# A change to a kernel

A Trainium2 kernel in raw Bass. Each change is traced through the code before it is run; then its result is given, and at the end why.

## The inputs

From the reference program:

~~~python
kernel_name = 'mk_seq_postln_d1_jaxref_r4_f3922a'
_drawn_inputs = setup_inputs
def setup_inputs(seed: int=0):
    np.random.seed(seed)
    _w = jnp.asarray
    def _L0_attn_setup():
        import jax, jax.numpy as jnp
        import numpy as np
        B, SEQ, EMBED, HEADS = (1, 1024, 1024, 16)
        HEAD_DIM = EMBED // HEADS
        ROT = 64
        MASKED_BIAS = -1000000000.0
        def _rotate_every_two(x):
            x1 = x[..., ::2]
            x2 = x[..., 1::2]
            return jnp.stack((-x2, x1), axis=-1).reshape(x.shape)
        def _apply_rope(x, sin, cos):
            sin = jnp.repeat(sin, 2, axis=-1)[None, :, None, :]
            cos = jnp.repeat(cos, 2, axis=-1)[None, :, None, :]
            return x * cos + _rotate_every_two(x) * sin
        key = jax.random.key(seed)
        ks = jax.random.split(key, 5)
        s = 0.02
        return {'hidden_states': jax.random.normal(ks[0], (B, SEQ, EMBED), jnp.float32), 'w_q': jax.random.normal(ks[1], (EMBED, EMBED), jnp.float32) * s, 'w_k': jax.random.normal(ks[2], (EMBED, EMBED), jnp.float32) * s, 'w_v': jax.random.normal(ks[3], (EMBED, EMBED), jnp.float32) * s, 'w_out': jax.random.normal(ks[4], (EMBED, EMBED), jnp.float32) * s}
    _L0_attn_in = _L0_attn_setup()
    def _L0_ffn_setup():
        import jax, jax.numpy as jnp
        import numpy as np
        key = jax.random.key(seed)
        k1, k2, k3 = jax.random.split(key, 3)
        B, S, D_in, D_out = (4, 512, 1024, 1024)
        x = jax.random.normal(k1, (B, S, D_in), dtype=jnp.float32)
        weight = jax.random.randint(k2, (D_out, D_in), -32, 32, dtype=jnp.int32).astype(jnp.int8)
        scales = (jax.random.uniform(k3, (D_out,), dtype=jnp.float32) * 0.002 + 0.0005).astype(jnp.float16)
        return {'x': x, 'weight': weight, 'scales': scales}
    _L0_ffn_in = _L0_ffn_setup()
    _d = {'L0_attn_hidden_states': _L0_attn_in['hidden_states'], 'L0_attn_w_q': _L0_attn_in['w_q'], 'L0_attn_w_k': _L0_attn_in['w_k'], 'L0_attn_w_v': _L0_attn_in['w_v'], 'L0_attn_w_out': _L0_attn_in['w_out'], 'L0_ffn_weight': _L0_ffn_in['weight'], 'L0_ffn_scales': _L0_ffn_in['scales']}
    _x0 = _d['L0_attn_hidden_states']
    _d['L0_attn_hidden_states'] = jax.random.normal(jax.random.fold_in(jax.random.key(seed), 1), (4, 512, 1024), dtype=_x0.dtype)
    del _x0
    return _d
def setup_inputs(seed=0):
    import zlib
    import numpy as np
    out = dict(_drawn_inputs(seed))
    spreads = {}
    factors = {}
    for name, (base, spread) in spreads.items():
        noise = np.random.default_rng([zlib.crc32(name.encode()), seed]).standard_normal(out[name].shape)
        drawn = base * np.exp(spread * noise) if base else spread * noise
        out[name] = jnp.asarray(drawn.astype(out[name].dtype))
    for name, factor in factors.items():
        out[name] = (out[name] * factor).astype(out[name].dtype)
    return out
~~~

## The kernel

This version passes the check below. Parts that the changes do not touch are left out, as marked.

~~~python
from contextlib import ExitStack
import concourse.bass as bass
from concourse import mybir
F32 = mybir.dt.float32
F32R = mybir.dt.float32r
F16 = mybir.dt.float16
I8 = mybir.dt.int8
I32 = mybir.dt.int32
ACT = mybir.ActivationFunctionType
ALU = mybir.AluOpType
P = 128
BATCHES, SEQ, EMBED = 4, 512, 1024
HEADS, HEAD_DIM = 16, 64
GROUPS = 4
GROUP_HEADS = HEADS // GROUPS
TOK_TILES = SEQ // P
E_TILES = EMBED // P
TASKS = TOK_TILES * GROUP_HEADS
UNIT = 1024
G_UNITS, WO_UNITS, W8_UNITS, X_UNITS = 6, 8, 8, 4
HALF = EMBED // 2
SCALE = float(HEAD_DIM) ** -0.5
# ... lines 23 to 29 stand in the diff
        def sb(name, shape, dt=F32):
            return ctx.enter_context(nc.sbuf_tensor(name, shape, dt))
        def pb(name):
            return ctx.enter_context(nc.psum_tensor(name, [P, 512], F32))
        def sem(name):
            return ctx.enter_context(nc.semaphore(name))
        x_raw = [sb(f"x_raw{i}", [P, UNIT]) for i in range(2)]
        w_raw = [sb(f"w_raw{i}", [P, UNIT]) for i in range(2)]
        w_hi = [sb(f"w_hi{i}", [P, UNIT], F32R) for i in range(4)]
        w_lo = [sb(f"w_lo{i}", [P, UNIT], F32R) for i in range(4)]
        x_hi = sb("x_hi", [P, E_TILES, SEQ], F32R)
        x_lo = sb("x_lo", [P, E_TILES, SEQ], F32R)
        ot_hi = sb("ot_hi", [P, TOK_TILES, E_TILES, P], F32R)
        ot_lo = sb("ot_lo", [P, TOK_TILES, E_TILES, P], F32R)
        w8_raw = sb("w8_raw", [P, W8_UNITS * UNIT // 4], I32)
        w8 = w8_raw[:, :].bitcast(I8).rearrange("p (u c) -> p u c", u=W8_UNITS)
        y = [sb(f"y{t}", [P, EMBED]) for t in range(TOK_TILES)]
        qk_hi = sb("qk_hi", [P, QKU, SEQ], F32R)
        qk_lo = sb("qk_lo", [P, QKU, SEQ], F32R)
        qk_raw = [sb(f"qk_raw{u}", [P, SEQ]) for u in range(QKU)]
        qk_swap = [sb(f"qk_swap{i}", [P, SEQ]) for i in range(2)]
# ... lines 51 to 70 stand in the diff
        rstd = sb("rstd", [P, TOK_TILES])
        minus_half = sb("minus_half", [P, 1])
        turn = sb("turn", [P, 2 + TOK_TILES])
# ... lines 74 to 81 stand in the diff
        stored = [sem(f"stored{t}") for t in range(TOK_TILES)]
        swapped = [sem(f"swapped{i}") for i in range(2)]
        tables_loaded = sem("tables_loaded")
        w8_loaded = sem("w8_loaded")
        consts_ready = sem("consts_ready")
        consts_step = sem("consts_step")
        scale_ready = sem("scale_ready")
        w_hi_ready, w_ready = sem("w_hi_ready"), sem("w_ready")
        x_hi_ready, x_ready = sem("x_hi_ready"), sem("x_ready")
        qk_done, v_done = sem("qk_done"), sem("v_done")
        qk_evacuated = sem("qk_evacuated")
        sin_mul, cos_mul, roped = sem("sin_mul"), sem("cos_mul"), sem("roped")
        qk_hi_ready, qk_ready = sem("qk_hi_ready"), sem("qk_ready")
# ... lines 95 to 102 stand in the diff
        rstd_ready, x1_done = sem("rstd_ready"), sem("x1_done")
        x1tt_done, x1t_hi_ready, x1t_ready = sem("x1tt_done"), sem("x1t_hi_ready"), sem("x1t_ready")
        w8_ready, w8_free, ffn_done = sem("w8_ready"), sem("w8_free"), sem("ffn_done")
        z_mul, z_added, z_done = sem("z_mul"), sem("z_added"), sem("z_done")
        block = ctx.enter_context(nc.Block())
# ... lines 108 to 115 stand in the diff
            return groups * G_UNITS + b * WO_UNITS
        G_SLOT = [0, 1, 0, 1, 2, 3]
        SPLIT_STEP = {2: 3, 3: 6, 4: 8, 5: 9}
        AHEAD_STEP = {0: 10, 1: 12}
# ... lines 120 to 132 left out
        @block.sync
        def _(sp):
            def load_w(row, pos, unit, wait=True):
                i = unit % 2
                if wait:
                    sp.wait_ge(w_ready, pos - 1)
                sp.wait_ge(consts_ready, 1)
                sp.dma_start(w_raw[i][:, :], w_units[row, :, :]).then_inc(w_loaded[i], 16)
            def load_x(b, x, wait=True):
                if wait:
                    sp.wait_ge(x_ready, b * X_UNITS + (x - 1))
                    sp.wait_ge(consts_ready, 1)
                sp.dma_start(x_raw[x % 2][:, :], x_units[b * X_UNITS + x, :, :]).then_inc(x_loaded[x % 2], 16)
            def load_rows(b, t):
                sp.dma_start(y[t][:, :], x_rows[b * TOK_TILES + t, :, :]).then_inc(y_loaded[t], 16)
            def prologue():
                g0 = (GROUPS - 1) * G_UNITS
                sp.dma_start(w_raw[0][:, :], w_units[g0, :, :]).then_inc(w_loaded[0], 16)
                for x in range(X_UNITS):
                    load_x(0, x, wait=x >= 2)
# ... lines 153 to 159 stand in the diff
                    load_w(k, G_UNITS + k, k)
                sp.dma_start(w8_raw[:, :], w8_units).then_inc(w8_loaded, 16)
                for t in range(TOK_TILES):
                    load_rows(0, t)
# ... lines 164 to 177 left out
            def tail(b, groups):
# ... lines 179 to 183 left out
                for t in range(TOK_TILES):
                    sp.wait_ge(z_done, b * TOK_TILES + (t + 1))
                    sp.wait_ge(consts_ready, 1)
                    sp.dma_start(out[b * TOK_TILES + t, :, :], y[t][:, :]).then_inc(stored[t], 16)
                if groups is not BATCHES * GROUPS:
                    for t in range(TOK_TILES):
                        sp.wait_ge(stored[t], b * 16 + 16)
                        sp.wait_ge(consts_ready, 1)
                        load_rows(b + 1, t)
            program(body, tail, prologue, sp)
            for t in range(TOK_TILES):
                sp.wait_ge(stored[t], BATCHES * 16)
        @block.gpsimd
        def _(pool):
            def split_lo(pos, loads, unit, slot):
                pool.wait_ge(w_hi_ready, pos + 1)
                nc.gpsimd.tensor_tensor(w_lo[slot][:, :], w_raw[unit % 2][:, :], f32(w_hi[slot][:, :]),
                                        ALU.subtract).then_inc(w_ready, 1)
            def rotate_sin(m, u):
                pool.wait_ge(swapped[u % 2], (m * 2 + u // 2 + 1) * 64)
                if isinstance(m, int) and m == 0 and u == 0:
                    pool.wait_ge(tables_loaded, 48)
                nc.gpsimd.tensor_tensor(qk_swap[u % 2][:, :], qk_swap[u % 2][:, :], sin_sb[:, :],
                                        ALU.mult).then_inc(sin_mul, 1)
            def group(m, tails, ahead_m, ahead):
                for s in range(STEPS + 2):
                    for k, at in SPLIT_STEP.items():
                        if at == s and m is not None:
# ... lines 212 to 215 left out
                    if s >= 5 and (s - 5) % 3 == 0 and (s - 5) // 3 < QKU and m is not None:
                        rotate_sin(m, (s - 5) // 3)
            def prologue():
                nc.gpsimd.memset(mask[:, :], 0.0).then_inc(consts_step, 1)
                nc.gpsimd.memset(ident[:, :], 0.0).then_inc(consts_step, 1)
                nc.gpsimd.memset(minus_half[:, :], -0.5).then_inc(consts_step, 1)
                pool.wait_ge(consts_step, 3)
                nc.gpsimd.affine_select(out=mask[:, SEQ - P:SEQ], in_=mask[:, SEQ - P:SEQ],
                                        compare_op=ALU.is_ge, fill=MASKED, base=0, pattern=[[-1, P]],
                                        channel_multiplier=1).then_inc(consts_step, 1)
# ... lines 226 to 232 stand in the diff
            def body(b, g, ahead, fill=True, new_x=False):
                n = b * GROUPS + g
                group(n + 1 if fill else None, b, n + 2, ahead)
            def tail(b, groups):
                for w in range(2, WO_UNITS):
                    split_lo(wo_pos(groups, b) + w, None, w, w % 4)
                def rsqrt(which, t):
                    pool.wait_ge(ve_done, b * 8 + (4 * which + t + 1))
                    nc.gpsimd.tensor_tensor(rstd[:, t:t + 1], var_eps[:, t:t + 1], minus_half[:, :],
# ... lines 242 to 246 left out
                if groups is not BATCHES * GROUPS:
                    for k in range(2):
                        pool.wait_ge(w8_free, b * 3 + (k + 1))
                        split_lo(wo_pos(groups, b) + WO_UNITS + k, None, k, k)
# ... lines 251 to 253 left out
        def _(act):
            def copy(dst, src):
                return nc.scalar.activation(dst, src, ACT.Copy)
            def split_hi(loads, unit, slot):
                act.wait_ge(w_loaded[unit % 2], (loads + 1) * 16)
                copy(w_hi[slot][:, :], w_raw[unit % 2][:, :]).then_inc(w_hi_ready, 1)
            def g_loads(m, tails, k):
                return m * (G_UNITS // 2) + tails * (WO_UNITS // 2) + k // 2
            def split_g(m, tails, k):
                if not (isinstance(m, int) and m == 0 and k in (0, 1, 4, 5)):
                    if k < 4:
                        act.wait_ge(qk_done, m * QKU + (k - 1))
                    else:
                        act.wait_ge(v_done, m * VU)
                split_hi(g_loads(m, tails, k), k, G_SLOT[k])
            def split_x(b, x):
                if not isinstance(b, int) or b > 0:
                    act.wait_ge(v_done, b * GROUPS * VU)
                act.wait_ge(x_loaded[x % 2], (b * 2 + x // 2 + 1) * 16)
                copy(x_hi[:, 2 * x:2 * x + 2, :], x_raw[x % 2][:, :].rearrange("p (e s) -> p e s", e=2))\
                    .then_inc(x_hi_ready, 1)
            def evacuate_qk(m, u):
                act.wait_ge(qk_done, m * QKU + (u + 1))
                if not (isinstance(m, int) and m == 0):
                    act.wait_ge(qk_ready, m * QKU + (u - QKU + 1))
                copy(qk_raw[u][:, :], u_ps[u % 2][:, :]).then_inc(qk_evacuated, 1)
            def swap_qk(m, u):
                act.wait_ge(qk_evacuated, m * QKU + (u + 1))
                if u >= 2 or not (isinstance(m, int) and m == 0):
                    act.wait_ge(roped, m * QKU + (u - 1))
# ... lines 284 to 286 left out
            def qk_round(m, u):
                act.wait_ge(roped, m * QKU + (u + 1))
                if not (isinstance(m, int) and m == 0):
                    act.wait_ge(s_done, m * TASKS)
                copy(qk_hi[:, u, :], qk_raw[u][:, :]).then_inc(qk_hi_ready, 1)
# ... lines 292 to 323 stand in the diff
                        split_x(b + 1, 2 * s)
# ... lines 325 to 338 stand in the diff
                        if at == s and m is not None:
                            split_g(m, tails, k)
                    for k, at in AHEAD_STEP.items():
                        if at == s and ahead == "group":
                            split_g(ahead_m, tails, k)
# ... lines 344 to 355 stand in the diff
                for x in range(X_UNITS):
                    split_x(0, x)
# ... lines 358 to 364 stand in the diff
            def tail(b, groups):
                for w in range(2, WO_UNITS):
                    if w < 4:
                        act.wait_ge(v_done, groups * VU)
                    elif w < 7:
                        act.wait_ge(wo_slot_free, b * 6 + (w - 3))
                    else:
                        act.wait_ge(op_done, b * 8 + 4)
                    split_hi(groups * (G_UNITS // 2) + b * (WO_UNITS // 2) + w // 2, w, w % 4)
                def int8_weights(f):
                    if f % 4 < 3:
                        act.wait_ge(wo_slot_free, b * 6 + (f % 4 + 4))
                    else:
                        act.wait_ge(op_done, b * 8 + 8)
                    act.wait_ge(w8_loaded, 16)
                    slot = w_hi[f] if f < 4 else w_lo[f - 4]
                    copy(slot[:, :], w8[:, f, :]).then_inc(w8_ready, 1)
# ... lines 382 to 388 stand in the diff
                x1t_round(0)
                for f in range(4, W8_UNITS):
                    int8_weights(f)
                for t in range(1, TOK_TILES):
                    x1t_round(t)
                if groups is not BATCHES * GROUPS:
                    for k in range(2):
                        act.wait_ge(ffn_done, b * 8 + 7)
                        split_hi(groups * (G_UNITS // 2) + (b + 1) * (WO_UNITS // 2) + k // 2, k, k)
            program(body, tail, prologue, act)
        @block.vector
        def _(dve):
            def x_low(b, x):
                dve.wait_ge(x_hi_ready, b * X_UNITS + (x + 1))
                nc.vector.tensor_tensor(x_lo[:, 2 * x:2 * x + 2, :],
                                        x_raw[x % 2][:, :].rearrange("p (e s) -> p e s", e=2),
                                        f32(x_hi[:, 2 * x:2 * x + 2, :]), ALU.subtract).then_inc(x_ready, 1)
            def rotate_cos(m, u):
                dve.wait_ge(swapped[u % 2], (m * 2 + u // 2 + 1) * 64)
                if isinstance(m, int) and m == 0 and u == 0:
                    dve.wait_ge(tables_loaded, 48)
                nc.vector.tensor_tensor(qk_raw[u][:, :], qk_raw[u][:, :], cos_sb[:, :], ALU.mult)\
                    .then_inc(cos_mul, 1)
            def rotate_add(m, u):
                dve.wait_ge(sin_mul, m * QKU + (u + 1))
                dve.wait_ge(cos_mul, m * QKU + (u + 1))
                nc.vector.tensor_tensor(qk_raw[u][:, :], qk_raw[u][:, :], qk_swap[u % 2][:, :], ALU.add)\
                    .then_inc(roped, 1)
            def qk_low(m, u):
                dve.wait_ge(qk_hi_ready, m * QKU + (u + 1))
                nc.vector.tensor_tensor(qk_lo[:, u, :], qk_raw[u][:, :], f32(qk_hi[:, u, :]), ALU.subtract)\
                    .then_inc(qk_ready, 1)
# ... lines 421 to 463 stand in the diff
                        x_low(b + 1, 2 * s)
                        x_low(b + 1, 2 * s + 1)
# ... lines 466 to 486 stand in the diff
                    x_low(0, x)
                group(None, 0, 0, 0, False)
            def body(b, g, ahead, fill=True, new_x=False):
                n = b * GROUPS + g
                group(n, b, g, n + 1 if fill else None, new_x)
            def tail(b, groups):
                def half_stats(t, h, seen):
                    nc.vector.bn_stats(stats[:, t, 6 * h:6 * h + 6], y[t][:, h * HALF:(h + 1) * HALF])\
                        .then_inc(stats_done, 1)
                def row_stats(which, t, stats_seen):
                    dve.wait_ge(stats_done, b * 16 + stats_seen)
                    nc.vector.memset(turn[:, 2 + t:3 + t], 0.0).then_inc(mv_done, 1)
                    nc.vector.bn_aggr(mean_var[:, t, :], stats[:, t, :]).then_inc(mv_done, 1)
                    dve.wait_ge(mv_done, b * 16 + 2 * (4 * which + t + 1))
                    nc.vector.tensor_scalar(var_eps[:, t:t + 1], mean_var[:, t, 1:2], EPS, None, ALU.add)\
                        .then_inc(ve_done, 1)
                def normalise(which, t, ready):
                    dve.wait_ge(rstd_ready, b * 8 + (4 * which + t + 1))
                    nc.vector.tensor_scalar(y[t][:, :], y[t][:, :], mean_var[:, t, 0:1], rstd[:, t:t + 1],
                                            ALU.subtract, ALU.mult).then_inc(ready, 1)
                for q in range(2 * TOK_TILES):
                    h, t = q // TOK_TILES, q % TOK_TILES
                    if h == 0:
# ... lines 510 to 516 stand in the diff
                    if h == 1:
                        row_stats(0, t, q + 1)
                        if t >= 1:
                            normalise(0, t - 1, x1_done)
                normalise(0, TOK_TILES - 1, x1_done)
                def x1t_low(t):
# ... lines 523 to 529 stand in the diff
                x1t_low(0)
                for t in range(TOK_TILES):
                    for h in range(2):
                        q = 2 * t + h + 1
                        cols = slice(h * HALF, (h + 1) * HALF)
                        dve.wait_ge(ffn_done, b * 8 + q)
                        nc.vector.tensor_tensor(z_mul_sb[h][:, :], s_ps[h][:, :], scale_sb[:, cols], ALU.mult)\
                            .then_inc(z_mul, 1)
                        dve.wait_ge(z_mul, b * 8 + q)
                        nc.vector.tensor_tensor(y[t][:, cols], z_mul_sb[h][:, :], y[t][:, cols], ALU.add)\
# ... lines 540 to 550 left out
        def _(pe):
            def three(out_ap, a_hi, a_lo, b_hi, b_lo, first, last):
                nc.tensor.matmul(out_ap, a_hi, b_lo, start=first, stop=False)
                nc.tensor.matmul(out_ap, a_lo, b_hi, start=False, stop=False)
                return nc.tensor.matmul(out_ap, a_hi, b_hi, start=False, stop=last)
            def project_qk(m, tails, u, e, new_x_batch):
                if e == 0:
                    pe.wait_ge(w_ready, g_pos(m, tails) + (u + 1))
                    if u >= 2:
                        pe.wait_ge(qk_evacuated, m * QKU + (u - 1))
                    elif not (isinstance(m, int) and m == 0):
                        pe.wait_ge(v_ready, m * VU + (u - 1))
# ... lines 563 to 565 left out
                cols = slice(e * P, (e + 1) * P)
                mm = three(u_ps[u % 2][:, :], w_hi[slot][:, cols], w_lo[slot][:, cols],
                           x_hi[:, e, :], x_lo[:, e, :], e == 0, e == E_TILES - 1)
                if e == E_TILES - 1:
                    mm.then_inc(qk_done, 1)
            def project_v(m, tails, v, half, e):
                t = (2 if v == 0 else 0) + half
                if e == 0 and half == 0:
                    pe.wait_ge(w_ready, g_pos(m, tails) + G_UNITS)
                    pe.wait_ge(qk_evacuated, m * QKU + (3 + v))
                width = GROUP_HEADS * HEAD_DIM
                slot, cols = 2 + e // 4, slice((e % 4) * width, (e % 4 + 1) * width)
                tok = slice(t * P, (t + 1) * P)
                mm = three(u_ps[v][:, half * width:(half + 1) * width], x_hi[:, e, tok], x_lo[:, e, tok],
                           w_hi[slot][:, cols], w_lo[slot][:, cols], e == 0, e == E_TILES - 1)
                if half == 1 and e == E_TILES - 1:
                    mm.then_inc(v_done, 1)
            def fill_pieces(m, tails, new_x_batch):
                pieces = []
                for u in range(QKU):
                    pieces += [(project_qk, (m, tails, u, e, new_x_batch)) for e in range(E_TILES)]
                for v in range(VU):
                    for e2 in range(2 * E_TILES):
                        pieces.append((project_v, (m, tails, v, e2 // E_TILES, e2 % E_TILES)))
                return pieces
            def piece_range(s):
                u, third = s // 3, s % 3
# ... lines 593 to 600 stand in the diff
                    pe.wait_ge(qk_ready, n * QKU + 2)
                if tau == 2:
                    pe.wait_ge(qk_ready, n * QKU + 4)
                if tau >= 2:
                    pe.wait_ge(max_done, n * TASKS * 2 + 2 * (tau - 1))
                rows = slice(HEAD_DIM * (j % 2), HEAD_DIM * (j % 2) + HEAD_DIM)
                q, k, tok = 2 * (j // 2), 2 * (j // 2) + 1, slice(i * P, (i + 1) * P)
                three(s_ps[tau % 2][:, 0:w], qk_hi[rows, q, tok], qk_lo[rows, q, tok],
# ... lines 609 to 651 stand in the diff
            def prologue():
                pe.wait_ge(consts_ready, 1)
                group(None, 0, 0, 0, 0)
            def body(b, g, ahead, fill=True, new_x=False):
# ... lines 656 to 681 stand in the diff
                transpose_x1(0)
                for t in range(TOK_TILES):
                    pe.wait_ge(x1t_ready, b * 8 + (2 * t + 2))
                    for h in range(2):
                        if t >= 1:
                            pe.wait_ge(z_mul, b * 8 + (2 * t + h - 1))
                        for e in range(E_TILES):
# ... lines 689 to 691 left out
                            slot = w_hi[f] if f < 4 else w_lo[f - 4]
                            cols = slice((e % 2) * HALF, (e % 2 + 1) * HALF)
                            nc.tensor.matmul(s_ps[h][:, :], ot_lo[:, t, e, :], slot[:, cols],
                                             start=e == 0, stop=False)
                            mm = nc.tensor.matmul(s_ps[h][:, :], ot_hi[:, t, e, :], slot[:, cols],
                                                  start=False, stop=e == E_TILES - 1)
                            if t == TOK_TILES - 1 and h == 1 and e in (1, 3, 5):
                                mm.then_inc(w8_free, 1)
                        mm.then_inc(ffn_done, 1)
# ... lines 701 to 704 left out
def kernel(**inputs):
# ... lines 706 to 711 left out
    scales = np.asarray(inputs["L0_ffn_scales"])
    x_units = x.transpose(0, 2, 1).reshape(BATCHES, X_UNITS, 2, P, SEQ).transpose(0, 1, 3, 2, 4)
    x_units = x_units.reshape(BATCHES * X_UNITS, P, UNIT)
    def qk_unit(w, g, pair):
        rows = w[(GROUP_HEADS * g + 2 * pair) * HEAD_DIM:][:2 * HEAD_DIM]
        rows = rows.reshape(2, HEAD_DIM // 2, 2, EMBED).transpose(0, 2, 1, 3).reshape(P, E_TILES, P)
        return rows.transpose(2, 1, 0).reshape(P, UNIT)
    def v_unit(g, half):
        width = GROUP_HEADS * HEAD_DIM
        rows = wv[g * width:(g + 1) * width].reshape(width, E_TILES, P)[:, 4 * half:4 * half + 4]
        return rows.transpose(2, 1, 0).reshape(P, UNIT)
    def out_unit(w, u):
        h, e = u // 4, 2 * (u % 4)
        rows = w[h * HALF:(h + 1) * HALF].reshape(HALF, E_TILES, P)[:, e:e + 2]
# ... lines 726 to 752 left out
~~~

## The check

Each version is built for the chip and then run in the instruction-level simulator with its race detector on. The run must end, and the outputs must be finite and agree with the reference within bounds. A version can fail by a data race, a semaphore race, a deadlock, NaN or inf, wrong values, a read of memory that it has not written, or a refusal by the build. The simulator fills memory that was never written with NaN and refuses most reads of bytes that still belong to an earlier tile. The race detector takes semaphore waits and drains, with what follows from them, as order. Queue order serves between TensorE's matmuls and transposes, except in the row-tile case below; on another engine it does not order a compute instruction's write after an earlier compute instruction's read, whatever the distance. It also counts as data races, when nothing orders them, two engines on one PSUM bank and 32-partition quadrant, reads included; two matmuls from different row tiles of one tiling mode into one bank and quadrant; and two Pool instructions in which different Q7 cores both read or both write the same 16 partitions, the cores being counted from each operand's start partition. A wait on an engine's compute instruction covers its earlier compute instructions. Most reads of SBUF or PSUM bytes last written under another tensor's name are refused, padding included.

## Change 1, to the kernel above

~~~diff
--- before.py
+++ after.py
@@ -23,7 +23,9 @@
 MASKED = -1.0e30
 EPS = 1e-05
 QKU, VU = 4, 2
-STEPS = TASKS + 2
+PAIRS = TASKS // 2
+UNITS = TASKS // 4
+STEPS = TASKS + 4
 def layer_program(nc, x_units, x_rows, w_units, w8_units, scales, cos_table, sin_table, out):
     ctx = ExitStack()
     with ctx:
@@ -51,20 +53,19 @@
         cos_sb = sb("cos_sb", [P, SEQ])
         sin_sb = sb("sin_sb", [P, SEQ])
         v_sb = sb("v_sb", [P, TOK_TILES, GROUP_HEADS, 2 * HEAD_DIM], F32R)
-        prob = [sb(f"prob{i}", [P, SEQ]) for i in range(2)]
-        pt_hi = [sb(f"pt_hi{i}", [P, SEQ], F32R) for i in range(2)]
-        pt_lo = [sb(f"pt_lo{i}", [P, SEQ], F32R) for i in range(2)]
-        o_lo = sb("o_lo", [P, GROUP_HEADS, HEAD_DIM])
-        o_sum = sb("o_sum", [P, GROUP_HEADS, HEAD_DIM])
-        o_norm = sb("o_norm", [P, GROUP_HEADS, HEAD_DIM])
+        prob = [sb(f"prob{i}", [P, SEQ]) for i in range(3)]
+        pt_hi = [sb(f"pt_hi{i}", [P, TOK_TILES, 2 * P], F32R) for i in range(2)]
+        pt_lo = [sb(f"pt_lo{i}", [P, TOK_TILES, 2 * P], F32R) for i in range(2)]
+        o_part = sb("o_part", [P, 2 * P])
+        o_sum = sb("o_sum", [P, 2 * P])
         mask = sb("mask", [P, SEQ])
         ident = sb("ident", [P, P])
         scale_sb = sb("scale_sb", [P, EMBED])
-        scale_raw = sb("scale_raw", [P, EMBED], F16)
-        z_mul_sb = [sb(f"z_mul_sb{h}", [P, HALF]) for h in range(2)]
+        scale_raw = prob[2][:, :].bitcast(F16)
+        z_mul_sb = prob[0:2]
         neg_max = sb("neg_max", [P, 2])
-        row_sum = sb("row_sum", [P, 2, GROUP_HEADS])
-        row_rec = sb("row_rec", [P, GROUP_HEADS])
+        row_sum = sb("row_sum", [P, 2])
+        row_rec = sb("row_rec", [P, 2])
         stats = sb("stats", [P, TOK_TILES, 12])
         mean_var = sb("mean_var", [P, TOK_TILES, 2])
         var_eps = sb("var_eps", [P, TOK_TILES])
@@ -74,8 +75,8 @@
         u_ps = [pb("u_ps0"), pb("u_ps1")]
         s_ps = [pb("s_ps0"), pb("s_ps1")]
         t_ps = [pb("t_ps0"), pb("t_ps1")]
-        pv_ps = pb("pv_ps")
-        ott_ps = pb("ott_ps")
+        o_ps = [pb("o_ps0"), pb("o_ps1")]
+        op_ps = [s_ps + u_ps, t_ps + o_ps]
         w_loaded = [sem(f"w_loaded{i}") for i in range(2)]
         x_loaded = [sem(f"x_loaded{i}") for i in range(2)]
         y_loaded = [sem(f"y_loaded{t}") for t in range(TOK_TILES)]
@@ -95,8 +96,8 @@
         v_hi_ready, v_ready = sem("v_hi_ready"), sem("v_ready")
         s_done, max_done, exp_done = sem("s_done"), sem("max_done"), sem("exp_done")
         t_done, pt_hi_ready, pt_ready = sem("t_done"), sem("pt_hi_ready"), sem("pt_ready")
-        pv_done, o_lo_ready, rec_done = sem("pv_done"), sem("o_lo_ready"), sem("rec_done")
-        o_sum_done, o_ready, ott_done = sem("o_sum_done"), sem("o_ready"), sem("ott_done")
+        rec_done, norm_done = sem("rec_done"), sem("norm_done")
+        pv_done, o_part_ready, o_sum_done = sem("pv_done"), sem("o_part_ready"), sem("o_sum_done")
         ot_hi_ready, ot_ready = sem("ot_hi_ready"), sem("ot_ready")
         wo_slot_free, op_done, op_added = sem("wo_slot_free"), sem("op_done"), sem("op_added")
         stats_done, mv_done, ve_done = sem("stats_done"), sem("mv_done"), sem("ve_done")
@@ -108,8 +109,15 @@
         def f32(ap):
             return ap.bitcast(F32)
         def task(tau):
-            i = TOK_TILES - 1 - tau // GROUP_HEADS
-            return i, tau % GROUP_HEADS, P * (i + 1)
+            i = TOK_TILES - 1 - 2 * (tau // PAIRS) - tau % 2
+            return i, tau // 2 % GROUP_HEADS, P * (i + 1)
+        def unit_tiles(w):
+            return slice(2, 4) if w < UNITS // 2 else slice(0, 2)
+        def v_parts(tiles, part):
+            blocks = v_sb[:, tiles, :, :].rearrange("p t (a j) (c d) -> p (t a) (j c) d", j=2, c=2)
+            return blocks[:, :, 0:4:3, :] if part == "hi" else blocks[:, :, 1:3, :]
+        def head_rows(j):
+            return slice(j * HEAD_DIM, (j + 1) * HEAD_DIM), slice(j * 2 * P, (j + 1) * 2 * P)
         def g_pos(m, tails):
             return m * G_UNITS + tails * WO_UNITS
         def wo_pos(groups, b):
@@ -153,7 +161,7 @@
                 sp.dma_start(w_raw[1][:, :], w_units[g0 + 1, :, :]).then_inc(w_loaded[1], 16)
                 sp.dma_start(cos_sb[:, :], cos_table).then_inc(tables_loaded, 16)
                 sp.dma_start(sin_sb[:, :], sin_table).then_inc(tables_loaded, 16)
-                sp.dma_start(scale_raw[:, :], scales.partition_broadcast(P)).then_inc(tables_loaded, 16)
+                sp.dma_start(scale_raw, scales.partition_broadcast(P)).then_inc(tables_loaded, 16)
                 for k in range(2, G_UNITS):
                     load_w(g0 + k, k, k)
                 for k in range(2):
@@ -226,7 +234,7 @@
                 nc.gpsimd.affine_select(out=ident[:, :], in_=ident[:, :], compare_op=ALU.not_equal, fill=1.0,
                                         base=0, pattern=[[-1, P]], channel_multiplier=1).then_inc(consts_step, 1)
                 pool.wait_ge(consts_step, 5)
-                nc.gpsimd.memset(minus_half[:, :], -0.5).then_inc(consts_ready, 1)
+                nc.gpsimd.memset(turn[:, :], 0.0).then_inc(consts_ready, 1)
                 for k in range(2):
                     split_lo(k, None, k, k)
                 group(0, 0, 1, "group")
@@ -292,32 +300,33 @@
             def v_round(m, v):
                 act.wait_ge(v_done, m * VU + (v + 1))
                 if not (isinstance(m, int) and m == 0):
-                    act.wait_ge(pv_done, m * TASKS + ((8 if v == 0 else 16) - TASKS))
+                    act.wait_ge(pv_done, m * PAIRS + ((4 if v == 0 else 8) - PAIRS))
                 tiles = slice(2, 4) if v == 0 else slice(0, 2)
-                copy(v_sb[:, tiles, :, 0:HEAD_DIM],
-                     u_ps[v][:, :].rearrange("p (t h d) -> p t h d", t=2, h=GROUP_HEADS)).then_inc(v_hi_ready, 1)
+                copy(v_parts(tiles, "hi"), u_ps[v][:, :].rearrange("p (a j d) -> p a j d", j=2, d=HEAD_DIM))\
+                    .then_inc(v_hi_ready, 1)
             def exponentiate(n, tau):
                 i, j, w = task(tau)
                 act.wait_ge(max_done, n * TASKS * 2 + 2 * (tau + 1))
-                nc.scalar.activation(prob[tau % 2][:, 0:w], prob[tau % 2][:, 0:w], ACT.Exp,
+                nc.scalar.activation(prob[tau % 3][:, 0:w], prob[tau % 3][:, 0:w], ACT.Exp,
                                      bias=neg_max[:, tau % 2:tau % 2 + 1], scale=-1.0,
-                                     accum_out=row_sum[:, i % 2, j:j + 1]).then_inc(exp_done, 1)
+                                     accum_out=row_sum[:, tau % 2:tau % 2 + 1]).then_inc(exp_done, 1)
             def pt_round(n, tau):
-                w = task(tau)[2]
+                i, p = task(tau)[0], tau // 2
                 act.wait_ge(t_done, n * TASKS + (tau + 1))
-                if tau >= 2:
-                    act.wait_ge(pv_done, n * TASKS + (tau - 1))
-                copy(pt_hi[tau % 2][:, 0:w], t_ps[tau % 2][:, 0:w]).then_inc(pt_hi_ready, 1)
-            def o_low(n, c):
-                act.wait_ge(pv_done, n * TASKS + GROUP_HEADS * (c + 1))
-                copy(o_lo[:, :, :], pv_ps[:, :].rearrange("p (h d) -> p h d", h=GROUP_HEADS)[:, :, HEAD_DIM:])\
-                    .then_inc(o_lo_ready, 1)
-            def ot_round(b, g, n, c):
-                t = TOK_TILES - 1 - c
-                act.wait_ge(ott_done, n * TOK_TILES + (c + 1))
+                if p >= 2 and tau % 2 == 0:
+                    act.wait_ge(pv_done, n * PAIRS + (p - 1))
+                copy(pt_hi[p % 2][:, 0:i + 1, i % 2 * P:i % 2 * P + P],
+                     t_ps[tau % 2][:, 0:(i + 1) * P].rearrange("p (k q) -> p k q", q=P)).then_inc(pt_hi_ready, 1)
+            def o_move(n, w):
+                act.wait_ge(pv_done, n * PAIRS + (2 * w + 2))
+                for j in range(2):
+                    rows, cols = head_rows(j)
+                    copy(o_part[rows, :], o_ps[w % 2][head_rows(1 - j)[0], cols]).then_inc(o_part_ready, 1)
+            def ot_round(g, n, w):
+                act.wait_ge(o_sum_done, n * UNITS * 2 + (2 * w + 2))
                 act.wait_ge(consts_ready, 1)
-                copy(ot_hi[:, t, bass.ts(g, 2), :],
-                     ott_ps[:, 0:2 * P].rearrange("p (e q) -> p e q", e=2)).then_inc(ot_hi_ready, 1)
+                copy(ot_hi[:, unit_tiles(w), bass.ds(g * 2 + w % 2, 1), :].rearrange("p t e q -> p t (e q)"),
+                     o_sum[:, :].rearrange("p (t q) -> p t q", q=P)).then_inc(ot_hi_ready, 1)
             def group(n, b, g, m, tails, ahead_m, ahead, new_x):
                 for s in range(STEPS + 2):
                     if new_x and s < 2:
@@ -325,14 +334,14 @@
                         split_x(b + 1, 2 * s + 1)
                     if m is not None and s % 3 == 0 and 1 <= s // 3 <= QKU:
                         evacuate_qk(m, s // 3 - 1)
-                    if n is not None and 1 <= s <= TASKS:
-                        pt_round(n, s - 1)
-                    if n is not None and s >= 5 and (s - 5) % 4 == 0:
-                        o_low(n, (s - 5) // 4)
+                    if n is not None and 2 <= s < TASKS + 2:
+                        pt_round(n, s - 2)
                     if n is not None and s < TASKS:
                         exponentiate(n, s)
-                    if n is not None and s >= 6 and (s - 6) % 4 == 0:
-                        ot_round(b, g, n, (s - 6) // 4)
+                    if n is not None and s >= 8 and s % 4 == 0:
+                        o_move(n, (s - 8) // 4)
+                    if n is not None and s >= 9 and s % 4 == 1:
+                        ot_round(g, n, (s - 9) // 4)
                     if m is not None and s % 3 == 1 and 1 <= s // 3 <= QKU:
                         swap_qk(m, s // 3 - 1)
                     for k, at in SPLIT_STEP.items():
@@ -344,12 +353,12 @@
                         if at == s and ahead == "wo":
                             act.wait_ge(qk_done, ahead_m * QKU + (k - 1))
                             split_hi(g_loads(ahead_m, tails, k), k, k)
-                    if m is not None and s == 15:
+                    if m is not None and s == 16:
                         v_round(m, 0)
                     if m is not None and s in (16, 17):
                         for u in (2 * (s - 16), 2 * (s - 16) + 1):
                             qk_round(m, u)
-                    if m is not None and s == 18:
+                    if m is not None and s == STEPS:
                         v_round(m, 1)
             def prologue():
                 split_g(0, 0, 0)
@@ -358,7 +367,7 @@
                 split_g(0, 0, 1)
                 group(None, 0, 0, 0, 0, 1, "group", False)
                 act.wait_ge(tables_loaded, 48)
-                copy(scale_sb[:, :], scale_raw[:, :]).then_inc(scale_ready, 1)
+                copy(scale_sb[:, :], scale_raw).then_inc(scale_ready, 1)
             def body(b, g, ahead, fill=True, new_x=False):
                 n = b * GROUPS + g
                 group(n, b, g, n + 1 if fill else None, b, n + 2, ahead, new_x)
@@ -382,7 +391,7 @@
                 def x1t_round(t):
                     for k in range(2):
                         act.wait_ge(x1tt_done, b * 8 + (2 * t + k + 1))
-                        copy(ot_hi[:, t, 4 * k:4 * k + 4, :], t_ps[k][:, :].rearrange("p (e q) -> p e q", e=4))\
+                        copy(ot_hi[:, t, 4 * k:4 * k + 4, :], u_ps[k][:, :].rearrange("p (e q) -> p e q", e=4))\
                             .then_inc(x1t_hi_ready, 1)
                 for f in range(4):
                     int8_weights(f)
@@ -421,43 +430,46 @@
             def v_low(m, v):
                 tiles = slice(2, 4) if v == 0 else slice(0, 2)
                 dve.wait_ge(v_hi_ready, m * VU + (v + 1))
-                nc.vector.tensor_tensor(v_sb[:, tiles, :, HEAD_DIM:],
-                                        u_ps[v][:, :].rearrange("p (t h d) -> p t h d", t=2, h=GROUP_HEADS),
-                                        f32(v_sb[:, tiles, :, 0:HEAD_DIM]), ALU.subtract).then_inc(v_ready, 1)
+                nc.vector.tensor_tensor(v_parts(tiles, "lo"),
+                                        u_ps[v][:, :].rearrange("p (a j d) -> p a j d", j=2, d=HEAD_DIM),
+                                        f32(v_parts(tiles, "hi")), ALU.subtract).then_inc(v_ready, 1)
             def row_max(n, tau):
                 w = task(tau)[2]
                 dve.wait_ge(s_done, n * TASKS + (tau + 1))
                 nc.vector.memset(turn[:, tau % 2:tau % 2 + 1], 0.0).then_inc(max_done, 1)
                 dve.wait_ge(consts_ready, 1)
-                nc.vector.tensor_tensor_reduce(out=prob[tau % 2][:, 0:w], in0=s_ps[tau % 2][:, 0:w],
+                nc.vector.tensor_tensor_reduce(out=prob[tau % 3][:, 0:w], in0=s_ps[tau % 2][:, 0:w],
                                                in1=mask[:, SEQ - w:SEQ], scale=-SCALE, scalar=3.0e38,
                                                op0=ALU.add, op1=ALU.min,
                                                accum_out=neg_max[:, tau % 2:tau % 2 + 1]).then_inc(max_done, 1)
+            def normalise_p(n, tau):
+                dve.wait_ge(exp_done, n * TASKS + (tau + 1))
+                w, col = task(tau)[2], slice(tau % 2, tau % 2 + 1)
+                nc.vector.reciprocal(row_rec[:, col], row_sum[:, col]).then_inc(rec_done, 1)
+                dve.wait_ge(rec_done, n * TASKS + (tau + 1))
+                nc.vector.tensor_scalar(prob[tau % 3][:, 0:w], prob[tau % 3][:, 0:w], row_rec[:, col], None,
+                                        ALU.mult).then_inc(norm_done, 1)
             def pt_low(n, tau):
-                w = task(tau)[2]
+                i, p = task(tau)[0], tau // 2
+                block = (slice(None), slice(0, i + 1), slice(i % 2 * P, i % 2 * P + P))
                 dve.wait_ge(pt_hi_ready, n * TASKS + (tau + 1))
-                nc.vector.tensor_tensor(pt_lo[tau % 2][:, 0:w], t_ps[tau % 2][:, 0:w],
-                                        f32(pt_hi[tau % 2][:, 0:w]), ALU.subtract).then_inc(pt_ready, 1)
-            def o_normalise(n, c):
-                i = TOK_TILES - 1 - c
-                o = n * TOK_TILES + (c + 1)
-                dve.wait_ge(exp_done, n * TASKS + GROUP_HEADS * (c + 1))
-                nc.vector.reciprocal(row_rec[:, :], row_sum[:, i % 2, :]).then_inc(rec_done, 1)
-                dve.wait_ge(o_lo_ready, o)
-                nc.vector.tensor_tensor(o_sum[:, :, :],
-                                        pv_ps[:, :].rearrange("p (h d) -> p h d", h=GROUP_HEADS)[:, :, 0:HEAD_DIM],
-                                        o_lo[:, :, :], ALU.add).then_inc(o_sum_done, 1)
-                dve.wait_ge(rec_done, o)
-                dve.wait_ge(o_sum_done, o)
-                nc.vector.tensor_tensor(o_norm[:, :, :], o_sum[:, :, :],
-                                        row_rec[:, :].unsqueeze(2).to_broadcast([P, GROUP_HEADS, HEAD_DIM]),
-                                        ALU.mult).then_inc(o_ready, 1)
-            def ot_low(g, n, c):
-                t = TOK_TILES - 1 - c
-                dve.wait_ge(ot_hi_ready, n * TOK_TILES + (c + 1))
-                nc.vector.tensor_tensor(ot_lo[:, t, bass.ts(g, 2), :],
-                                        ott_ps[:, 0:2 * P].rearrange("p (e q) -> p e q", e=2),
-                                        f32(ot_hi[:, t, bass.ts(g, 2), :]), ALU.subtract).then_inc(ot_ready, 1)
+                nc.vector.tensor_tensor(pt_lo[p % 2][block],
+                                        t_ps[tau % 2][:, 0:(i + 1) * P].rearrange("p (k q) -> p k q", q=P),
+                                        f32(pt_hi[p % 2][block]), ALU.subtract).then_inc(pt_ready, 1)
+            def o_add(n, w):
+                dve.wait_ge(o_part_ready, n * UNITS * 2 + (2 * w + 2))
+                for j in range(2):
+                    rows, cols = head_rows(j)
+                    nc.vector.tensor_tensor(o_sum[rows, :], o_ps[w % 2][rows, cols], o_part[rows, :], ALU.add)\
+                        .then_inc(o_sum_done, 1)
+            def ot_low(g, n, w):
+                block = (slice(None), unit_tiles(w), bass.ds(g * 2 + w % 2, 1), slice(None))
+                dve.wait_ge(ot_hi_ready, n * UNITS + (w + 1))
+                dve.wait_ge(o_sum_done, n * UNITS * 2 + (2 * w + 2))
+                nc.vector.tensor_tensor(ot_lo[block].rearrange("p t e q -> p t (e q)"),
+                                        o_sum[:, :].rearrange("p (t q) -> p t q", q=P),
+                                        f32(ot_hi[block].rearrange("p t e q -> p t (e q)")), ALU.subtract)\
+                    .then_inc(ot_ready, 1)
             def group(n, b, g, m, new_x):
                 for s in range(STEPS + 2):
                     if new_x and s < 2:
@@ -466,21 +478,23 @@
                     if n is not None and s < TASKS:
                         row_max(n, s)
                     if n is not None and 1 <= s <= TASKS:
-                        pt_low(n, s - 1)
-                    if n is not None and s >= 5 and (s - 5) % 4 == 0:
-                        o_normalise(n, (s - 5) // 4)
-                    if n is not None and s >= 6 and (s - 6) % 4 == 0:
-                        ot_low(g, n, (s - 6) // 4)
+                        normalise_p(n, s - 1)
+                    if n is not None and 2 <= s < TASKS + 2:
+                        pt_low(n, s - 2)
+                    if n is not None and s >= 8 and s % 4 == 0:
+                        o_add(n, (s - 8) // 4)
+                    if n is not None and s >= 9 and s % 4 == 1:
+                        ot_low(g, n, (s - 9) // 4)
                     if m is not None and s >= 5 and (s - 5) % 3 == 0 and (s - 5) // 3 < QKU:
                         rotate_cos(m, (s - 5) // 3)
                     if m is not None and s >= 6 and (s - 6) % 3 == 0 and (s - 6) // 3 < QKU:
                         rotate_add(m, (s - 6) // 3)
-                    if m is not None and s == 15:
+                    if m is not None and s == 16:
                         v_low(m, 0)
                     if m is not None and s in (16, 17):
                         for u in (2 * (s - 16), 2 * (s - 16) + 1):
                             qk_low(m, u)
-                    if m is not None and s == 18:
+                    if m is not None and s == STEPS:
                         v_low(m, 1)
             def prologue():
                 for x in range(X_UNITS):
@@ -510,7 +524,7 @@
                         dve.wait_ge(y_loaded[t], b * 16 + 16)
                     cols = slice(h * HALF, (h + 1) * HALF)
                     dve.wait_ge(op_done, b * 8 + (q + 1))
-                    nc.vector.tensor_tensor(y[t][:, cols], u_ps[q % 2][:, :], y[t][:, cols], ALU.add)\
+                    nc.vector.tensor_tensor(y[t][:, cols], op_ps[h][t][:, :], y[t][:, cols], ALU.add)\
                         .then_inc(op_added, 1)
                     dve.wait_ge(op_added, b * 8 + (q + 1))
                     half_stats(t, h, None)
@@ -523,7 +537,7 @@
                     for k in range(2):
                         dve.wait_ge(x1t_hi_ready, b * 8 + (2 * t + k + 1))
                         nc.vector.tensor_tensor(ot_lo[:, t, 4 * k:4 * k + 4, :],
-                                                t_ps[k][:, :].rearrange("p (e q) -> p e q", e=4),
+                                                u_ps[k][:, :].rearrange("p (e q) -> p e q", e=4),
                                                 f32(ot_hi[:, t, 4 * k:4 * k + 4, :]), ALU.subtract)\
                             .then_inc(x1t_ready, 1)
                 dve.wait_ge(scale_ready, 1)
@@ -593,8 +607,8 @@
                 if u < QKU:
                     cut = [0, 3, 6, 8]
                     return u * 8 + cut[third], u * 8 + cut[third + 1]
-                cut = [0, 6, 11, 16]
-                return 32 + (u - QKU) * 16 + cut[third], 32 + (u - QKU) * 16 + cut[third + 1]
+                first = 8 * QKU + 4 * (s - 3 * QKU)
+                return first, first + 4
             def scores(n, b, tau):
                 i, j, w = task(tau)
                 if tau == 0:
@@ -609,43 +623,40 @@
                       qk_hi[rows, k, 0:w], qk_lo[rows, k, 0:w], True, True).then_inc(s_done, 1)
             def transpose_p(n, tau):
                 i = task(tau)[0]
-                pe.wait_ge(exp_done, n * TASKS + (tau + 1))
+                if tau >= 2:
+                    pe.wait_ge(pt_ready, n * TASKS + (tau - 1))
+                pe.wait_ge(norm_done, n * TASKS + (tau + 1))
                 for k in range(i + 1):
                     mm = nc.tensor.transpose(t_ps[tau % 2][:, k * P:(k + 1) * P],
-                                             prob[tau % 2][:, k * P:(k + 1) * P], ident[:, :])
+                                             prob[tau % 3][:, k * P:(k + 1) * P], ident[:, :])
                 mm.then_inc(t_done, 1)
-            def weigh_values(n, tau):
-                i, j, _ = task(tau)
-                if tau == 0:
+            def weigh_values(n, p):
+                i, j, _ = task(2 * p)
+                w = p // 2
+                if p == 0:
                     pe.wait_ge(v_ready, n * VU + VU)
-                pe.wait_ge(pt_ready, n * TASKS + (tau + 1))
-                o = pv_ps[:, j * P:(j + 1) * P]
+                if w >= 2 and p % 2 == 0:
+                    pe.wait_ge(o_sum_done, n * UNITS * 2 + 2 * (w - 1))
+                pe.wait_ge(pt_ready, n * TASKS + (2 * p + 2))
+                o = o_ps[w % 2][:, p % 2 * 2 * P:(p % 2 + 1) * 2 * P]
                 for k in range(i + 1):
-                    keys = slice(k * P, (k + 1) * P)
-                    nc.tensor.matmul(o, pt_lo[tau % 2][:, keys], v_sb[:, k, j, :], start=k == 0, stop=False)
-                    mm = nc.tensor.matmul(o, pt_hi[tau % 2][:, keys], v_sb[:, k, j, :], start=False, stop=k == i)
+                    q = slice(0 if k < i else P, 2 * P)
+                    nc.tensor.matmul(o[:, q], v_sb[:, k, j, :], pt_lo[p % 2][:, k, q], start=p % 2 == 0 and k == 0,
+                                     stop=False)
+                    mm = nc.tensor.matmul(o[:, q], v_sb[:, k, j, :], pt_hi[p % 2][:, k, q],
+                                          start=False, stop=k == i and p % 2 == 1)
                 mm.then_inc(pv_done, 1)
-            def transpose_o(n, c):
-                if c >= 1:
-                    pe.wait_ge(ot_ready, n * TOK_TILES + c)
-                pe.wait_ge(o_ready, n * TOK_TILES + (c + 1))
-                flat = o_norm[:, :, :].rearrange("p h d -> p (h d)")
-                for k in range(2):
-                    mm = nc.tensor.transpose(ott_ps[:, k * P:(k + 1) * P], flat[:, k * P:(k + 1) * P], ident[:, :])
-                mm.then_inc(ott_done, 1)
             def group(n, b, m, tails, new_x_batch):
                 pieces = fill_pieces(m, tails, new_x_batch) if m is not None else []
-                for s in range(STEPS + 1):
+                for s in range(STEPS):
                     if n is not None:
-                        if s >= 6 and (s - 6) % 4 == 0:
-                            transpose_o(n, (s - 6) // 4)
                         if s < TASKS:
                             scores(n, b, s)
-                        if 1 <= s <= TASKS:
-                            transpose_p(n, s - 1)
-                        if 2 <= s <= TASKS + 1:
-                            weigh_values(n, s - 2)
-                    if m is not None and s < STEPS:
+                        if 2 <= s < TASKS + 2:
+                            transpose_p(n, s - 2)
+                        if s >= 5 and s % 2 == 1:
+                            weigh_values(n, (s - 5) // 2)
+                    if m is not None:
                         first, end = piece_range(s)
                         for work, args in pieces[first:end]:
                             work(*args)
@@ -656,26 +667,26 @@
                 n = b * GROUPS + g
                 group(n, b, n + 1 if fill else None, b, b + 1 if new_x else None)
             def tail(b, groups):
-                pe.wait_ge(v_ready, groups * VU)
-                pe.wait_ge(ot_ready, b * 16 + 16)
-                for q in range(2 * TOK_TILES):
-                    h, t = q // TOK_TILES, q % TOK_TILES
-                    if q >= 2:
-                        pe.wait_ge(op_added, b * 8 + (q - 1))
-                    for e in range(E_TILES):
-                        w = 4 * h + e // 2
-                        if t == 0 and e % 2 == 0:
-                            pe.wait_ge(w_ready, wo_pos(groups, b) + (w + 1))
-                        cols = slice((e % 2) * HALF, (e % 2 + 1) * HALF)
-                        mm = three(u_ps[q % 2][:, :], ot_hi[:, t, e, :], ot_lo[:, t, e, :],
-                                   w_hi[w % 4][:, cols], w_lo[w % 4][:, cols], e == 0, e == E_TILES - 1)
-                        if t == TOK_TILES - 1 and e in (1, 3, 5):
-                            mm.then_inc(wo_slot_free, 1)
-                    mm.then_inc(op_done, 1)
+                for u in range(WO_UNITS):
+                    h, w = u // 4, u % 4
+                    pe.wait_ge(w_ready, wo_pos(groups, b) + (u + 1))
+                    if h == 0:
+                        pe.wait_ge(ot_ready, b * 16 + 4 * (w + 1))
+                    for t in range(TOK_TILES):
+                        if u == 0 and t == 2:
+                            pe.wait_ge(v_ready, groups * VU)
+                        for k in range(2):
+                            e, cols = 2 * w + k, slice(k * HALF, (k + 1) * HALF)
+                            mm = three(op_ps[h][t][:, :], ot_hi[:, t, e, :], ot_lo[:, t, e, :],
+                                       w_hi[w][:, cols], w_lo[w][:, cols], e == 0, e == E_TILES - 1)
+                        if w == 3:
+                            mm.then_inc(op_done, 1)
+                    if w < 3:
+                        mm.then_inc(wo_slot_free, 1)
                 def transpose_x1(t):
                     pe.wait_ge(x1_done, b * TOK_TILES + (t + 1))
                     for e in range(E_TILES):
-                        mm = nc.tensor.transpose(t_ps[e // 4][:, (e % 4) * P:(e % 4 + 1) * P],
+                        mm = nc.tensor.transpose(u_ps[e // 4][:, (e % 4) * P:(e % 4 + 1) * P],
                                                  y[t][:, e * P:(e + 1) * P], ident[:, :])
                         if e % 4 == 3:
                             mm.then_inc(x1tt_done, 1)
~~~

### Trace

1. Hunks in order.
- `PAIRS = 8`, `UNITS = 4`, `STEPS = 20`.
- `prob` grows to 3; `pt_hi`/`pt_lo` become [P,4,256]; new `o_part`; `o_sum` becomes [P,256]; `scale_raw` views `prob[2]`; `z_mul_sb = prob[0:2]`; `row_sum`, `row_rec` [P,2].
- PSUM: `o_ps0/1` replace `pv_ps`, `ott_ps`; `op_ps = [s_ps + u_ps, t_ps + o_ps]`.
- New semaphores `norm_done`, `o_part_ready`.
- New `task` order, `v_parts`, `head_rows`.
- The scale DMA lands in `prob[2]`; Pool memsets `turn`.
- ACT: `v_round`, `exponentiate`, `pt_round`, `o_move`, `ot_round`, new steps.
- DVE: `normalise_p`, `pt_low`, `o_add`, `ot_low`.
- PE: `piece_range`, `transpose_p`, `weigh_values` with V stationary, tail loop over weight units; x1 transposes go to `u_ps`.

2. Space. PSUM stays at 8 banks. Added per partition: `prob` 2048; `pt` 4 × 2048 = 8192; `row_rec`/`row_sum` shrink by 32. Removed: three 1024 tiles for two (−1024), `scale_raw` −2048, `z_mul_sb` −4096. Net +3040 bytes.
Total in KiB: x_raw 8, w_raw 8, w_hi/lo 32, x_hi/lo 32, ot 32, w8 8, y 16, qk_hi/lo 16, qk_raw 8, qk_swap 4, cos/sin 4, v_sb 8, prob 6, pt 16, o 2, mask 2, ident 0.5, scale_sb 4 = 206.5 KiB = 211,456 bytes. Small tensors: 8+8+8+192+32+16+16+4+24 = 308. Sum 211,764. The Trainium skill, "SBUF — State Buffer", gives about 208 KiB usable, 212,992 bytes. It fits with about 1,100 bytes spare before alignment.

3. Indices. `task`: tau 0→(3,0), 1→(2,0), 7→(2,3), 8→(1,0), 15→(0,3). Even tau has odd i, columns 128:256 of `pt`; odd tau fills 0:128 for k ≤ i−1. `weigh_values` reads columns 0:128 only for `k < i`, which are written. `v_parts`: head 0 is [hi|lo], head 1 [lo|hi], so `o_add` takes hi rows in place and `o_move` brings lo rows across. `piece_range`: s=12→32..36, s=19→60..64, all 64 pieces. The second pair's first matmul has no `start`, finds columns 256:512 cleared by the first pair's `start`, and overwrites. Values are consistent.

4. Do `o_add`'s inputs start legally? `o_ps[rows]` is PSUM, `o_part[rows]` SBUF, same partitions; one PSUM input. `o_move` (ACT) finishes both copies before `o_add` passes `o_part_ready >= 2w+2`; banks are not shared in time.

5. Is `scale_raw` read before `prob[2]` is overwritten? The copy is at the end of ACT's prologue, after `qk_round` and `v_round(0,1)`. `row_max(n,2)` waits `s_done` 3. `scores(2)` waits `max_done` 2 and `qk_ready` 4, which involve nothing on ACT after `v_round(0,1)`. But `scores(2)` is PE step 2; `row_max(2)` is DVE step 2, after `normalise_p(0)` at step 1, which waits `exp_done >= 1`. `exponentiate(0)` follows the scale copy on ACT, and a wait on a compute instruction covers its engine's earlier compute instructions. Ordered through `exp_done`.

6. `prob[tau % 3]`: `row_max(tau)` writes over what `transpose_p(tau-3)` read. PE issues that at step tau−1, before `scores(tau)` at step tau; `s_done` covers it. `exponentiate(tau-3)` precedes that transpose through `norm_done`. Closed.

7. `neg_max[tau % 2]`: `row_max(tau)` against the bias read of `exponentiate(tau-2)`. DVE step tau−1 ran `normalise_p(tau-2)`, waiting `exp_done >= tau-1`. That wait sits earlier on the same queue, so it orders the write.

8. `row_sum[tau % 2]`: `exponentiate(tau)` writes what `reciprocal(tau-2)` read. It waits `max_done >= 2(tau+1)`, from `row_max(tau)` at DVE step tau; the reciprocal was step tau−1. Covered.

9. `row_rec[tau % 2]`: `reciprocal(tau)` (step tau+1) overwrites what the `tensor_scalar` of tau−2 (step tau−1) read, same engine. It waits `exp_done >= tau+1`; that exp waited on `row_max(tau)`, later on DVE than the `tensor_scalar`. The chain closes it.

10. `t_ps[tau % 2]`: `transpose_p` waits `pt_ready >= tau-1` for tau ≥ 2. For tau 0,1 of the next group, `weigh_values(7)` waited `pt_ready` 16 earlier on PE. `pt_hi[p % 2]`: waits `pv_done >= p-1` at even tau. For p=0,1 of group n+1, ACT's `o_move(n,3)` at step 20 waited `pv_done` 8n+8. `pt_lo` follows through `pt_hi_ready`. No gap.

11. `o_ps[w % 2]`: for w ≥ 2, `o_sum_done >= 2(w-1)` covers `o_add(w-2)` and, through it, `o_move`. For w=0 of group n+1 no such wait: the readers are `o_add(n,2)` (DVE step 16); for w=1, `o_add(n,3)` (step 20). `weigh_values(n+1,0)` waits `pt_ready` from `pt_low` of group n+1, later on DVE than both. Ordered.

12. `o_part`: `o_move(w)` (ACT step 8+4w) overwrites what `o_add(w-1)` read. ACT's `ot_round(w-1)` at step 5+4w waited `o_sum_done >= 2w`. Closed by that wait.

13. `o_sum`: `o_add(w)` overwrites what `ot_round(w-1)` (ACT) and `ot_low(w-1)` (DVE, step 5+4w) read. ACT: `o_part_ready` from `o_move(w)` covers it. DVE: queue order does not order a write after a read. A chain is needed: `o_move(w)` waits `pv_done >= 2w+2`; `weigh_values(2w+1)` waits `pt_ready >= 4w+4`, from `pt_low(4w+3)` at DVE step 4w+5. In that step `pt_low` comes before `ot_low(w-1)`, so it does not cover it. Other ACT waits before `o_move(w)`: for w ≤ 1, `exponentiate(s)` precedes it in step 8+4w. For w=1, `exponentiate(12)` waits `row_max(12)`, later than `ot_low(0)` at step 9. For w=2, step 16: `exponentiate(15)` follows `row_max(15)`, later than `ot_low(1)` at 13. For w=3: `ot_low(2)` is DVE step 17, `o_move(3)` ACT step 20.

14. Does anything cover w=3? ACT steps 17–20: `pt_round(15)` waits `t_done` 16, from `transpose_p(15)`, which waited `norm_done` 16 (step 16) and `pt_ready` 14 (step 15). `ot_round(2)` waits `o_add(2)`, step 16. `qk_round` waits `roped` (step 15 at latest) and `s_done`. `o_move(3)` waits `pv_done` 8: `pt_low(15)`, step 17, before `ot_low(2)`. `v_round(m,1)` comes after `o_move(3)`. On DVE, after `ot_low(2)`: `qk_low(m,2)`, `qk_low(m,3)` wait `qk_hi_ready`, from ACT step 17, with no link to `ot_low(2)`; steps 18 and 19 are empty; `o_add(3)` waits only `o_part_ready`. No engine waits `ot_ready` inside a group now: the removed `transpose_o` took `pe.wait_ge(ot_ready, ...)` with it. PE's `project_v` waits `qk_evacuated` and `w_ready` only. So the write of `o_sum` by `o_add(n,3)` has no semaphore order after the read by `ot_low(n,2)`. This holds in the first attention group on every schedule.

15. Remaining places. Deadlock: `v_round(m,0)` needs piece 47 (PE step 15), reachable; `o_move(w)` needs PE step 7+4w, which needs DVE step 4w+5, reachable. Tail: `op_done` increments run h0 t0..3, h1 t0..3, matching `q`; `ot_ready >= 4(w+1)` assumes group order matches g, set in `program`, which is left out. `transpose_x1(0)` into `u_ps` waits `x1_done`, after all adds from `u_ps`. The FFN's `s_ps` writes follow `x1t_ready`. `turn` is memset by Pool before `consts_ready`, yet `row_max` memsets it before that wait; `s_done` follows PE's `consts_ready` wait, so ordered.

16. Weighing. The SBUF total is close but fits by the printed sizes; a build refusal of `v_parts` or alignment is only possible. The unordered write after read on `o_sum` in step 14 is certain under the stated detector rule and arises at step 20 of the first group, ahead of any tail matter. The forecast is a data race.

Verdict before the run: it fails with a data race (chance of passing: 10 in 100).

### Result

The version failed with a data race.

~~~text
RaceCondition: Single-core race (core 0)
WRITE(o_sum) without proper synchronization with prior op READ(o_sum) which is DVE instruction #134, but this WRITE is only synchronized with DVE instructions through #133.
Prior Instruction I-2776 : DVE TensorTensor out=[dt.float32r@ot_lo_set:R[DVE_tmp_2781][[4096, 128], [1024, 2], [1, 128]]] in=[dt.float32@o_sum_set:[[256, 128], [1, 256]], dt.float32@ot_hi_set:R[DVE_tmp_2779][[4096, 128], [1024, 2], [1, 128]]] op=AluOpType.subtract  update:S[ot_ready]++1
Current Instruction I-2790 : DVE TensorTensor wait:S[o_part_ready]>=R[DVE_tmp_2787] out=[dt.float32@o_sum_set:[[256, 64], [1, 256]]] in=[dt.float32@o_ps1_set:[[512, 64], [1, 256]], dt.float32@o_part_set:[[256, 64], [1, 256]]] op=AluOpType.add  update:S[o_sum_done]++1
~~~

## Trying a fix

Step 14 found this fault. The prior `READ(o_sum)`, DVE #134, is `ot_low(n, 2)`; the write reads `o_ps1_set`, so it is `o_add(n, 3)`, synchronized only through #133. A repair must order the write after that read: `o_add` can wait for the `ot_ready` increment of the preceding unit.

~~~diff
--- before.py
+++ after.py
@@ -458,4 +458,6 @@
                                         f32(pt_hi[p % 2][block]), ALU.subtract).then_inc(pt_ready, 1)
             def o_add(n, w):
+                if w >= 1:
+                    dve.wait_ge(ot_ready, n * UNITS + w)
                 dve.wait_ge(o_part_ready, n * UNITS * 2 + (2 * w + 2))
                 for j in range(2):
~~~

`ot_low` increments `ot_ready` four times per group, so `n * UNITS + w` names unit `w - 1`, already issued on DVE: no deadlock. Later increments follow the wait. Unit 0 is ordered by the next group's `max_done`, `exp_done` and `pv_done` chain. No space is added. The remaining risk is a hidden fault in later groups or the tail, such as `z_mul_sb` sharing `prob[0:2]`, whose guarding waits partly lie in left-out lines. Chance of passing: 77 in 100.

The patched version passed the check.

The run confirms that the wait orders `o_add` after the earlier `ot_low` read; the patched version was not run on a chip. It is a cure, not a quieting: the add now waits for that instruction to complete. For units 1 and 2 the order already existed. The printed code shows no other place to mend.

## Why change 1 failed

The rule comes from the check: outside TensorE, queue order does not order a compute instruction's write after an earlier compute instruction's read. In the passing kernel `o_sum` was read by the multiply that raised `o_ready`. The next add followed `ot_low`'s wait on `ot_hi_ready`, which stood behind `ott_done` and `o_ready`. The Trainium skill, "VectorE: DVE Perf Modes", measures stale data for a same-engine read after a write. The order here is the other one, a write after a read, and that measurement does not settle whether a chip would be harmed.

The trace in hindsight. The forecast was right. Steps 13 and 14 decided it, and both hold: they cleared units 1 and 2 and left unit 3 open.

In step 2 the shrink of `row_rec` and `row_sum` by 32 bytes, the net of 3040 and the total of 211,764 recount correctly. The kernel built, which settles the doubts about SBUF space and `v_parts`.

Step 15 rested on left-out lines for the group order in `program`. The patched version passes with the tail unchanged, so the check found no fault there.

To carry over. When a change reuses one staging tile across units and the same non-TensorE engine both reads and rewrites it, check the semaphore chain for every unit. Check the last unit most of all, because the per-step waits that covered the earlier units have ended by then.
